# A change to a kernel

A Trainium2 kernel in raw Bass for eight cores. Each change is traced through the code before it is run; then its result is given, and at the end why.

## The inputs

From the reference program:

~~~python
kernel_name = 'mk_sandwich_d1_jaxref_1024_ee0b01'
def setup_inputs(seed: int = 0):
    np.random.seed(seed)
    _w = jnp.asarray
    def _L0_attn_setup():
        import jax, jax.numpy as jnp
        import numpy as np
        DIM = 1024
        def _circ_conv(x, key):
            D = x.shape[-1]
            return jnp.fft.irfft(jnp.fft.rfft(x, axis=-1) * jnp.fft.rfft(key), n=D, axis=-1)
        def _circ_corr(x, key):
            D = x.shape[-1]
            return jnp.fft.irfft(jnp.fft.rfft(x, axis=-1) * jnp.conj(jnp.fft.rfft(key)), n=D, axis=-1)
        key = jax.random.key(seed)
        k0, k1, k2 = jax.random.split(key, 3)
        B, T, D = (4, 2048, DIM)
        x = jax.random.normal(k0, (B, T, D), dtype=jnp.float32)
        bind_key = jax.random.normal(k1, (D,), dtype=jnp.float32) * 0.02
        unbind_key = jax.random.normal(k2, (D,), dtype=jnp.float32) * 0.02
        gate = jnp.ones((1,), dtype=jnp.float32)
        decay = jnp.asarray(0.9, dtype=jnp.float32)
        return {'x': x, 'bind_key': bind_key, 'unbind_key': unbind_key, 'gate': gate, 'decay': decay}
    _L0_attn_in = _L0_attn_setup()
    def _L0_ffn_setup():
        import jax, jax.numpy as jnp
        import numpy as np
        DIM = 1024
        HIDDEN = 3072
        SCALE = 1.0 / 127.0
        def _dequant(w_int, dtype):
            return w_int.astype(dtype) * jnp.asarray(SCALE, dtype)
        key = jax.random.key(seed)
        k_x, k_g, k_u, k_d = jax.random.split(key, 4)
        x = jax.random.normal(k_x, (4, 2048, DIM), dtype=jnp.float32)
        w_gate = jax.random.randint(k_g, (HIDDEN, DIM), -127, 128, dtype=jnp.int32)
        w_up = jax.random.randint(k_u, (HIDDEN, DIM), -127, 128, dtype=jnp.int32)
        w_down = jax.random.randint(k_d, (DIM, HIDDEN), -127, 128, dtype=jnp.int32)
        return {'x': x, 'w_gate': w_gate, 'w_up': w_up, 'w_down': w_down}
    _L0_ffn_in = _L0_ffn_setup()
    _d = {
        "L0_attn_x": _L0_attn_in["x"],
        "L0_attn_bind_key": _L0_attn_in["bind_key"],
        "L0_attn_unbind_key": _L0_attn_in["unbind_key"],
        "L0_attn_gate": _L0_attn_in["gate"],
        "L0_attn_decay": _L0_attn_in["decay"],
        "L0_ffn_w_gate": _L0_ffn_in["w_gate"],
        "L0_ffn_w_up": _L0_ffn_in["w_up"],
        "L0_ffn_w_down": _L0_ffn_in["w_down"],
    }
    _x0 = _d["L0_attn_x"]
    _d["L0_attn_x"] = jax.random.normal(jax.random.fold_in(jax.random.key(seed), 1), (8, 2048, 1024), dtype=_x0.dtype)
    del _x0
    return _d
~~~

## The kernel

This version passes the check below.

~~~python
import itertools
import numpy as np
from contextlib import ExitStack
import concourse.bass as bass
import concourse.mybir as mybir
from concourse.bass_utils import run_bass_kernel_spmd
F32 = mybir.dt.float32
F16 = mybir.dt.float16
BF16 = mybir.dt.bfloat16
I32 = mybir.dt.int32
AF = mybir.ActivationFunctionType
ALU = mybir.AluOpType
TN = 16
ND = 8
NH = 24
NSLOT = 4
EPS = 1e-5
INV_D = 1.0 / 1024.0
INV127 = 1.0 / 127.0
class Prog:
    def __init__(self, nc, es):
        self.nc, self.es = nc, es
        self.q = {k: [] for k in ("tensor", "vector", "scalar", "gpsimd", "sync")}
        self.sem, self.val, self.seen = {}, {}, {}
        for k in ("tensor", "vector", "scalar", "gpsimd"):
            self.new_sem(k)
    def new_sem(self, name):
        self.sem[name] = self.es.enter_context(self.nc.semaphore("s_" + name))
        self.val[name] = 0
    def wait(self, eng, *toks):
        for tok in toks:
            if tok is None:
                continue
            if isinstance(tok, list):
                self.wait(eng, *tok)
                continue
            name, v = tok
            if self.seen.get((eng, name), 0) >= v:
                continue
            self.seen[(eng, name)] = v
            self.q[eng].append(lambda e, s=self.sem[name], v=v: e.wait_ge(s, v))
    def put(self, eng, fn, *toks, sig=True):
        self.wait(eng, *toks)
        if not sig:
            self.q[eng].append(fn)
            return None
        self.val[eng] += 1
        self.q[eng].append(lambda e, f=fn, s=self.sem[eng]: f(e).then_inc(s, 1))
        return (eng, self.val[eng])
    def dma(self, eng, out, in_, name, *toks):
        if name not in self.sem:
            self.new_sem(name)
        self.wait(eng, *toks)
        self.val[name] += 16
        self.q[eng].append(lambda e, o=out, i=in_, s=self.sem[name]: e.dma_start(out=o, in_=i).then_inc(s, 16))
        return (name, self.val[name])
def build_nc():
    nc = bass.Bass("TRN2", target_bir_lowering=False)
    xin = nc.dram_tensor("xin", [TN, 128, 1024], F32, kind="ExternalInput")
    hki = nc.dram_tensor("hki", [128, 789], F32, kind="ExternalInput")
    csti = nc.dram_tensor("csti", [128, 256], F16, kind="ExternalInput")
    csei = nc.dram_tensor("csei", [128, 384], F16, kind="ExternalInput")
    cspi = nc.dram_tensor("cspi", [128, 512], F16, kind="ExternalInput")
    idni = nc.dram_tensor("idni", [128, 128], F16, kind="ExternalInput")
    scai = nc.dram_tensor("scai", [128, 2], F32, kind="ExternalInput")
    wgu = nc.dram_tensor("wgu", [NH, 128, 2048], I32, kind="ExternalInput")
    wdt = nc.dram_tensor("wdt", [128, NH * 1024], I32, kind="ExternalInput")
    out = nc.dram_tensor("out", [TN, 128, 1024], F32, kind="ExternalOutput")
    es = ExitStack()
    P = Prog(nc, es)
    top = [16512]
    def at(name, cols, dt, nbytes, off=None):
        if off is None:
            off = top[0]
            top[0] += (nbytes + 31) // 32 * 32
        return nc.alloc_sbuf_tensor_at(name, [128, cols], dt, offset=off), off
    X, XOFF = [], []
    for t in range(TN):
        h, o = at(f"x{t}", 1024, F32, 4096)
        X.append(h)
        XOFF.append(o)
    X2T, _ = at("x2t", 8192, F16, 16384)
    H, HOFF = [], []
    for e in range(NH):
        h, o = at(f"h{e}", 1024, F16, 2048)
        H.append(h)
        HOFF.append(o)
    WD, WDOFF = at("wd", NH * 1024, F16, NH * 2048)
    WGU, WOFF = [], []
    for i in range(3):
        wt, o = at(f"wgu{i}", 2048, F16, 4096)
        WGU.append(wt)
        WOFF.append(o)
    V, VOFF = [], []
    for i in range(2):
        h, o = at(f"v{i}", 1024, F32, 4096)
        V.append(h)
        VOFF.append(o)
    X2S, X2SOFF = at("x2s", 1024, F16, 2048)
    SIL = [at(f"sil{i}", 512, F16, 1024)[0] for i in range(2)]
    G, GOFF = at("g", 1408, BF16, 2816)
    PW, _ = at("pw", 512, F32, 2048)
    L, _ = at("l", 512, F16, 1024)
    IDN, _ = at("idn", 128, F16, 256)
    STA, _ = at("sta", 12 * 8, F32, 48 * 8)
    MV, _ = at("mv", 2 * TN, F32, 8 * TN)
    col = lambda n, w=TN: at(n, w, F32, 4 * w)[0]
    SCA, SIG, LND, S8 = col("sca", 2), col("sig", 1), col("lnd", 1), col("s8", 8)
    S8B = col("s8b", 8)
    Z, NHF, ONCE, HG = col("z", 1), col("nhf", 1), col("once", 1), col("hg", 1)
    R1, NB1 = col("r1"), col("nb1")
    SV, SW, SQV, R2, NC2 = col("sv"), col("sw"), col("sqv"), col("r2"), col("nc2")
    SX, SQX, R3, NB3 = col("sx"), col("sqx"), col("r3"), col("nb3")
    MA, TA, MB, TB, GF = col("ma"), col("ta"), col("mb"), col("tb"), col("gf")
    assert top[0] <= 229368, top[0]
    LF, _ = at("lf", 512, F32, 2048, HOFF[0])
    CST, _ = at("cst", 256, F16, 512, HOFF[1])
    CSE, _ = at("cse", 384, F16, 768, HOFF[1] + 512)
    HKF, _ = at("hkf", 789, F32, 3156, HOFF[2])
    WARM, _ = at("warm", 512, BF16, 1024, HOFF[5])
    HK, _ = at("hk", 789, BF16, 1578, HOFF[8])
    CSP, _ = at("csp", 512, F16, 1024, HOFF[9])
    WGU.append(at("wgu3", 2048, F16, 4096, HOFF[12])[0])
    XH = [[at(f"xh{c}_{i}", 1024, F16, 2048, HOFF[b + i])[0] for i in range(4)] for c, b in enumerate((20, 12, 20, 20))]
    ZT = [at(f"zt{c}", 4096, BF16, 8192, HOFF[b])[0] for c, b in enumerate((16, 8, 16, 16))]
    XT = [at(f"xt{i}", 1024, F16, 2048, HOFF[14 + i])[0] for i in range(2)]
    G32, _ = at("g32", 1024, F32, 4096, WDOFF + 5 * 8192)
    GP, _ = at("gp", 896, BF16, 1792, WDOFF + 5 * 8192 + 4096)
    GM, _ = at("gm", 896, BF16, 1792, WDOFF + 5 * 8192 + 4096 + 1792)
    G2, _ = at("g2", 1024, F32, 4096, WDOFF + 4 * 8192)
    JNK = [at(f"jnk{i}", 1024, BF16, 2048, HOFF[6 + i])[0] for i in range(2)]
    JNK.append(at("jnk2", 1024, BF16, 2048, X2SOFF)[0])
    X2S1, _ = at("x2s1", 1024, F16, 2048, HOFF[4])
    WP = [[at(f"wp{i}{j}", 2048, F16, 4096, o)[0] for j, o in enumerate(oo)]
          for i, oo in enumerate(((XOFF[0], XOFF[1]), (XOFF[2], XOFF[3]), (XOFF[7], HOFF[22])))]
    WPH, _ = at("wph", 8192, F16, 16384, HOFF[16])
    WS = [[at(f"ws{i}{j}", 1536, F16, 3072, XOFF[4] + 6144 * i + 3072 * j)[0] for j in range(2)] for i in range(2)]
    HB = H[0:22] + [at(f"hb{i}", 1024, F16, 2048, XOFF[2] + 2048 * i)[0] for i in range(2)]
    T2, T3, T4 = WGU[0], WGU[1], WGU[2]
    U1 = [at(f"u1{j}", 512, F32, 2048, o)[0] for j, o in enumerate((GOFF, VOFF[0]))]
    U2 = [at(f"u2{j}", 512, F32, 2048, o)[0] for j, o in enumerate((GOFF + 2048, VOFF[0] + 2048))]
    U3 = [at(f"u3{j}", 512, F32, 2048, o)[0] for j, o in enumerate((X2SOFF, VOFF[1]))]
    SILP = SIL + [at(f"silp{i}", 512, F16, 1024, VOFF[1] + 2048 + 1024 * i)[0] for i in range(2)]
    ps = lambda n, cols, dt: es.enter_context(nc.psum_tensor(n, [128, cols], dt))
    PA, PB, PC = ps("pa", 1024, F32), ps("pb", 1024, F32), ps("pc", 1024, F32)
    PS = ps("psc", 512, F32)
    PT = ps("pt", 1024, F16)
    ld_sca = P.dma("scalar", SCA[:], scai[:, :], "sca")
    ld_cst = P.dma("scalar", CST[:], csti[:, :], "cst")
    ld_x = []
    for t in range(TN):
        ld_x.append(P.dma("sync", X[t][:], xin[t, :, :], f"x{t}",
                          ld_x[t - 5] if t >= 5 else (ld_x[0] if t == 2 else None)))
        if t == 0:
            ld_hk = P.dma("sync", HKF[:], hki[:, :], "hk")
        if t == 1:
            ld_cse = P.dma("sync", CSE[:], csei[:, :], "cse")
        if t == 3:
            ld_csp = P.dma("sync", CSP[:], cspi[:, :], "csp")
            ld_idn = P.dma("sync", IDN[:], idni[:, :], "idn")
    ms_w = P.put("vector", lambda e: e.memset(WARM[:], 0.0))
    ms_nh = P.put("gpsimd", lambda e: e.memset(NHF[:], -0.5))
    ms_z = P.put("vector", lambda e: e.memset(Z[:], 0.0))
    free = {n: None for n in ("pa0", "pa1", "pb0", "pb1", "pc", "pc1", "ps", "pt")}
    def warm(n):
        for i in range(n):
            free["pb0"] = P.put("tensor", lambda e: e.matmul(
                PB[:, 0:512], WARM[:, 0:128], WARM[:], start=True, stop=True), ms_w, sig=(i == n - 1))
    def decay_chain():
        P.put("scalar", lambda e: e.activation(ONCE[:], NHF[:], AF.Exp, bias=0.0, scale=1.0), ms_nh)
        t = P.put("gpsimd", lambda e: e.tensor_scalar(LND[:], SCA[:, 0:1], -41.446532, -1.0, ALU.max, ALU.mult), ld_sca)
        t = P.put("scalar", lambda e: e.activation(SIG[:], LND[:], AF.Exp, bias=0.0, scale=1.0), t)
        t = P.put("scalar", lambda e: e.activation(LND[:], SIG[:], AF.Ln, bias=1.0, scale=1.0), t)
        tk["lf"] = P.put("scalar", lambda e: e.activation(
            LF[:, 0:128], CST[:, 0:128], AF.Exp, bias=0.0, scale=LND[:]), t, ld_cst)
    def key_cast():
        tk["hk"] = P.put("vector", lambda e: e.tensor_copy(HK[:], HKF[:]), ld_hk)
    def key_products(fc):
        for a in range(ND):
            tk[f"pg{fc}"] = P.put("tensor", lambda e, a=a: e.matmul(
                PC[:, 512 * fc:512 * fc + 512], HK[:, 135 * fc + a:135 * fc + a + 128],
                HK[:, 270 + a:270 + a + 512], start=(a == 0), stop=(a == ND - 1)),
                tk["hk"], sig=(a == ND - 1))
    tk = {}
    warm(28)
    st = [None] * TN
    ln1 = [None] * TN
    xh = [None] * TN
    scan = [[None] * ND for _ in range(4)]
    zt = [[None] * ND for _ in range(4)]
    s8 = [None] * 4
    retr = [None] * TN
    vv = [None] * TN
    sq = [None] * TN
    lna = [None] * TN
    x1 = [None] * TN
    c2 = [None] * TN
    sqx = [None] * TN
    ln2 = [None] * TN
    x2 = [None] * TN
    x2t = [None] * TN
    evt = [None] * TN
    def ln_stats(t):
        P.put("vector", lambda e: e.bn_stats(STA[:, 12 * (t % 8):12 * (t % 8) + 6], X[t][:, 0:512]), ld_x[t], sig=False)
        a = P.put("vector", lambda e: e.bn_stats(STA[:, 12 * (t % 8) + 6:12 * (t % 8) + 12], X[t][:, 512:1024]))
        st[t] = P.put("vector", lambda e: e.bn_aggr(MV[:, 2 * t:2 * t + 2], STA[:, 12 * (t % 8):12 * (t % 8) + 12]), a)
    def ts(dst, src, s1, s2, op0, op1, *toks):
        return P.put("gpsimd", lambda e: e.tensor_scalar(dst, src, s1, s2, op0, op1), *toks)
    def rpow(dst, src, s1, s2, op0, op1, *toks):
        a = ts(dst, src, s1, s2, op0, op1, *toks)
        return P.put("gpsimd", lambda e: e.tensor_tensor(dst, dst, NHF[:], ALU.pow), ms_nh, a)
    def ln1_small(t):
        c = slice(t, t + 1)
        a = rpow(R1[:, c], MV[:, 2 * t + 1:2 * t + 2], EPS, 1.0, ALU.add, ALU.mult, st[t])
        ln1[t] = ts(NB1[:, c], MV[:, 2 * t:2 * t + 1], R1[:, c], -1.0, ALU.mult, ALU.mult, a)
    def xhat(t, eng="gpsimd"):
        ch, i = t // 4, t % 4
        if eng == "scalar":
            xh[t] = P.put("scalar", lambda e: e.activation(
                XH[ch][i][:], X[t][:], AF.Identity, bias=NB1[:, t:t + 1], scale=R1[:, t:t + 1]), ln1[t])
        else:
            xh[t] = P.put("gpsimd", lambda e: e.tensor_scalar(
                XH[ch][i][:], X[t][:], R1[:, t:t + 1], NB1[:, t:t + 1], ALU.mult, ALU.add), ln1[t])
    xtmp = {}
    xf = [None] * TN
    def xhat2(t, eng="gpsimd"):
        if eng == "scalar":
            xtmp[t] = P.put("scalar", lambda e: e.activation(
                XT[t % 2][:], X[t][:], AF.Identity, bias=NB1[:, t:t + 1], scale=R1[:, t:t + 1]), ln1[t], xtmp.get(t % 2), scan[1])
        else:
            xtmp[t] = P.put("gpsimd", lambda e: e.tensor_scalar(
                XT[t % 2][:], X[t][:], R1[:, t:t + 1], NB1[:, t:t + 1], ALU.mult, ALU.add), ln1[t], xtmp.get(t % 2), scan[1])
    def xfold(t):
        ch, i = t // 4, t % 4
        old = scan[0] if ch == 2 else scan[2]
        P.put("vector", lambda e: e.tensor_tensor(
            XH[ch][i][:, 0:512], XT[t % 2][:, 0:512], XT[t % 2][:, 512:1024], ALU.add), xtmp[t], old, sig=False)
        xh[t] = xtmp[t % 2] = P.put("vector", lambda e: e.tensor_tensor(
            XH[ch][i][:, 512:1024], XT[t % 2][:, 0:512], XT[t % 2][:, 512:1024], ALU.subtract))
    def xhat_half(half, eng):
        lo, hi = 512 * half, 512 * half + 512
        if eng == "scalar":
            tok = P.put("scalar", lambda e: e.activation(
                XH[0][0][:, lo:hi], X[0][:, lo:hi], AF.Identity, bias=NB1[:, 0:1], scale=R1[:, 0:1]), ln1[0])
        else:
            tok = P.put("gpsimd", lambda e: e.tensor_scalar(
                XH[0][0][:, lo:hi], X[0][:, lo:hi], R1[:, 0:1], NB1[:, 0:1], ALU.mult, ALU.add), ln1[0])
        xh[0] = [xh[0], tok]
    def scan_mm(ch, d, bank, key):
        for sg in range(4):
            scan[ch][d] = P.put("tensor", lambda e, sg=sg: e.matmul(
                bank[:, 128 * sg:512], XH[ch][sg][:, 128 * d:128 * d + 128], L[:, 0:512 - 128 * sg],
                start=(sg == 0), stop=(sg == 3), skip_group_check=True),
                tk["l"], tk["l2"], xh[4 * ch + sg], free[key], sig=(sg == 3))
    def scan_ev(ch, d, bank, key):
        dst = ZT[ch][:, 512 * d:512 * d + 512]
        old = retr[3] if ch == 2 else (retr[11] if ch == 3 else None)
        zt[ch][d] = P.put("vector", lambda e: e.scalar_tensor_tensor(
            dst, PW[:], S8[:, d:d + 1], bank[:], ALU.mult, ALU.add), scan[ch][d], tk["pw"], s8[ch - 1], old)
        free[key] = zt[ch][d]
        if None not in zt[ch] and ch < 3:
            s8_op(ch, zt[ch])
    def s8_op(ch, toks):
        s8[ch] = P.put("vector", lambda e: e.tensor_copy(
            S8[:].rearrange("p (d o) -> p d o", o=1),
            ZT[ch][:].rearrange("p (d t) -> p d t", d=ND)[:, :, 511:512]), toks)
        if ch == 1:
            a = P.put("vector", lambda e: e.tensor_tensor(S8B[:, 0:4], S8[:, 0:4], S8[:, 4:8], ALU.add), s8[1])
            b = P.put("vector", lambda e: e.tensor_tensor(S8B[:, 4:8], S8[:, 0:4], S8[:, 4:8], ALU.subtract))
            s8[1] = P.put("vector", lambda e: e.tensor_copy(S8[:], S8B[:]), a, b)
    z0 = {}
    def scan_first():
        for d in range(ND):
            z0["mm"] = P.put("tensor", lambda e, d=d: e.matmul(
                PA[:, 128 * d:128 * d + 128], XH[0][0][:, 128 * d:128 * d + 128], L[:, 0:128],
                start=True, stop=True), tk["l"], xh[0], sig=(d == ND - 1))
    def zero_ev(half, eng):
        dst = ZT[0][:].rearrange("p (d t) -> p d t", d=ND)[:, 4 * half:4 * half + 4, 0:128]
        src = PA[:].rearrange("p (d t) -> p d t", d=ND)[:, 4 * half:4 * half + 4, :]
        if eng == "scalar":
            tok = P.put("scalar", lambda e: e.activation(dst, src, AF.Identity, bias=0.0, scale=1.0), z0["mm"])
        else:
            tok = P.put("vector", lambda e: e.tensor_copy(dst, src), z0["mm"])
        free[f"pa{half}"] = z0[half] = tok
    def scan_next(d):
        bank, key = SR[d % 5]
        for sg in range(4):
            lo, off = (0, 128) if sg == 0 else (128 * sg - 128, 0)
            scan[0][d] = P.put("tensor", lambda e, sg=sg, lo=lo, off=off: e.matmul(
                bank[:, lo:384], XH[0][sg][:, 128 * d:128 * d + 128], L[:, off:off + 384 - lo],
                start=(sg == 0), stop=(sg == 3), skip_group_check=True),
                tk["l"], tk["l2"], xh[sg], free[key], sig=(sg == 3))
    def next_ev(d, eng):
        bank, key = SR[d % 5]
        dst = ZT[0][:, 512 * d + 128:512 * d + 512]
        if eng == "scalar":
            zt[0][d] = P.put("scalar", lambda e: e.activation(dst, bank[:, 0:384], AF.Identity, bias=0.0, scale=1.0), scan[0][d])
        else:
            zt[0][d] = P.put("vector", lambda e: e.tensor_copy(dst, bank[:, 0:384]), scan[0][d])
        free[key] = zt[0][d]
    def retr_mm(t, fc, pair, keys):
        ch, i = t // 4, t % 4
        for a in range(ND):
            off = (512 * fc - 128 * a) % 1024
            retr[t] = P.put("tensor", lambda e, a=a, off=off: e.matmul(
                pair[:, 512 * fc:512 * fc + 512], ZT[ch][:, 512 * a + 128 * i:512 * a + 128 * i + 128],
                G[:, off:off + 512], start=(a == 0), stop=(a == ND - 1)),
                z0[a // 4] if t == 0 else zt[ch][a], tk['gr'], tk['g1'], [free[k] for k in keys], sig=(a == ND - 1))
    def retr2_mm(t):
        ch, i = t // 4, t % 4
        for a in range(ND):
            g, off, lo = (GP, 384 - 128 * a, 0) if a < 4 else (GM, 896 - 128 * a, 512)
            retr[t] = P.put("tensor", lambda e, a=a, g=g, off=off, lo=lo: e.matmul(
                PC[:, lo:lo + 512], ZT[ch][:, 512 * a + 128 * i:512 * a + 128 * i + 128],
                g[:, off:off + 512], start=(a % 4 == 0), stop=(a % 4 == 3)),
                zt[ch][a], tk["gp"], free["pc"], free["pc1"], sig=(a == ND - 1))
    def v2_op(t):
        v, r1 = V[t % 2], R1[:, t:t + 1]
        p, q = PC[:, 0:512], PC[:, 512:1024]
        a = [P.put("vector", lambda e, lo=lo: e.scalar_tensor_tensor(
            v[:, lo:lo + 512], X[t][:, lo:lo + 512], r1, p, ALU.mult, ALU.add), retr[t], ln1[t], x1[t - 2])
            for lo in (0, 512)]
        b = P.put("vector", lambda e: e.scalar_tensor_tensor(
            v[:, 0:512], q, 1.0, v[:, 0:512], ALU.mult, ALU.add, accum_out=SV[:, t:t + 1]), a[0])
        c = P.put("vector", lambda e: e.scalar_tensor_tensor(
            v[:, 512:1024], q, -1.0, v[:, 512:1024], ALU.mult, ALU.add, accum_out=SW[:, t:t + 1]), a[1])
        vv[t] = [b, c]
        free["pc"] = free["pc1"] = c
        sv2[t] = P.put("gpsimd", lambda e: e.tensor_tensor(SV[:, t:t + 1], SV[:, t:t + 1], SW[:, t:t + 1], ALU.add), b, c)
    sv2 = {}
    def v_op(t, pair, keys):
        vv[t] = P.put("vector", lambda e: e.scalar_tensor_tensor(
            V[t % 2][:], X[t][:], R1[:, t:t + 1], pair[:], ALU.mult, ALU.add, accum_out=SV[:, t:t + 1]),
            retr[t], ln1[t], x1[t - 2] if t >= 2 else None)
        for k in keys:
            free[k] = vv[t]
    jtok = [None, None, None]
    jseq = []
    def junk(t):
        i = len(jseq) % 2 if t < 8 else 2
        jseq.append(i)
        return i, JNK[i]
    def sq_op(t):
        i, jnk = junk(t)
        jtok[i] = sq[t] = P.put("scalar", lambda e: e.activation(
            jnk[:], V[t % 2][:], AF.Square, bias=NB1[:, t:t + 1], scale=1.0, accum_out=SQV[:, t:t + 1]),
            vv[t], ln1[t], x2t[6] if t >= 8 else None, jtok[i])
    def lna_pre(t):
        c = slice(t, t + 1)
        a = ts(MA[:, c], SV[:, c], INV_D, NB1[:, c], ALU.mult, ALU.add, vv[t], sv2.get(t))
        lna[t] = ts(TA[:, c], MA[:, c], MA[:, c], EPS, ALU.mult, ALU.subtract, a)
    def lna_post(t):
        c = slice(t, t + 1)
        lna[t] = rpow(R2[:, c], SQV[:, c], INV_D, TA[:, c], ALU.mult, ALU.subtract, lna[t], sq[t])
    def x1_op(t):
        x1[t] = P.put("vector", lambda e: e.scalar_tensor_tensor(
            X[t][:], V[t % 2][:], R2[:, t:t + 1], X[t][:], ALU.mult, ALU.add, accum_out=SX[:, t:t + 1]),
            lna[t], sq[t])
    def sqx_op(t):
        i, jnk = junk(t)
        jtok[i] = sqx[t] = P.put("scalar", lambda e: e.activation(
            jnk[:], X[t][:], AF.Square, bias=MV[:, 2 * t:2 * t + 1], scale=-1.0, accum_out=SQX[:, t:t + 1]), x1[t], jtok[i])
    def ln2_pre(t):
        c = slice(t, t + 1)
        a = ts(MB[:, c], SX[:, c], INV_D, MV[:, 2 * t:2 * t + 1], ALU.mult, ALU.subtract, x1[t])
        ln2[t] = ts(TB[:, c], MB[:, c], MB[:, c], EPS, ALU.mult, ALU.subtract, a)
    def ln2_post(t):
        c = slice(t, t + 1)
        a = rpow(R3[:, c], SQX[:, c], INV_D, TB[:, c], ALU.mult, ALU.subtract, ln2[t], sqx[t])
        ln2[t] = ts(NB3[:, c], SX[:, c], -INV_D, R3[:, c], ALU.mult, ALU.mult, a)
    def c2_small(t):
        c = slice(t, t + 1)
        c2[t] = ts(NC2[:, c], SV[:, c], INV_D, R2[:, c], ALU.mult, ALU.mult, lna[t])
    ORD2 = (8, 12, 9, 13, 10, 14, 11, 15)
    def x2_buf(t):
        return X2S1 if (t < 8 and t % 2 == 1) else X2S
    def x2_op(t):
        if t < 8:
            old = x2t[t - 2] if t >= 2 else None
        else:
            i = ORD2.index(t)
            old = x2t[ORD2[i - 1]] if i else sqx[15]
        x2[t] = P.put("scalar", lambda e: e.activation(
            x2_buf(t)[:], X[t][:], AF.Identity, bias=NB3[:, t:t + 1], scale=R3[:, t:t + 1]), ln2[t], old)
    def x2t_mm(t):
        for d in range(ND):
            x2t[t] = P.put("tensor", lambda e, d=d: e.transpose(
                PT[:, 128 * d:128 * d + 128], x2_buf(t)[:, 128 * d:128 * d + 128], IDN[:]),
                x2[t], ld_idn, free["pt"], sig=(d == ND - 1))
    def evt_op(t, eng, *toks):
        dst = X2T[:].rearrange("p (d t) -> p d t", d=ND)[:, :, 128 * (t % 8):128 * (t % 8) + 128]
        src = PT[:].rearrange("p (d t) -> p d t", d=ND)
        if eng == "scalar":
            evt[t] = P.put("scalar", lambda e: e.activation(dst, src, AF.Identity, bias=0.0, scale=1.0), x2t[t], *toks)
        else:
            evt[t] = P.put("vector", lambda e: e.tensor_copy(dst, src), x2t[t], *toks)
        free["pt"] = evt[t]
    def wslot(e):
        return (0, 1, 2, 3)[e % 4] if e < 12 else e % 3
    wload = {}
    wprev = {}
    last = {}
    for e in range(NH):
        wprev[e] = last.get(wslot(e))
        last[wslot(e)] = e
    upend = {}
    def load_w(e, *toks):
        i = wslot(e)
        wload[e] = P.dma("gpsimd", WGU[i][:], wgu[e, :, :], f"wg{i}", upend.get(wprev[e]), *toks)
    wd_tok = []
    def load_wd(i):
        old = tk["gp"] if i == 4 else (retr[15] if i == 5 else None)
        wd_tok.append(P.dma("gpsimd", WD[:, 4096 * i:4096 * i + 4096], wdt[:, 4096 * i:4096 * i + 4096], f"wd{i}", old))
    silt = [None, None]
    ht = {}
    dn_end = {}
    gu_end = {}
    def gu_bank(n):
        return ((PA, "pa0", "pa1"), (PB, "pb0", "pb1"))[n % 2]
    def gu_mm(n, e, c, half):
        s = wslot(e)
        ten, k0, k1 = gu_bank(n)
        ev = [evt[4 * c + i] for i in range(4)]
        for d in range(ND):
            tok = P.put("tensor", lambda e_, d=d: e_.matmul(
                ten[:, 512 * half:512 * half + 512], WGU[s][:, 1024 * half + 128 * d:1024 * half + 128 * d + 128],
                X2T[:, 1024 * d + 512 * c:1024 * d + 512 * c + 512], start=(d == 0), stop=(d == ND - 1)),
                wload[e], ev, free[(k0, k1)[half]], sig=(d == ND - 1))
        upend[e] = gu_end[(n, half)] = tok
    def silu_op(n):
        ten, k0, _ = gu_bank(n)
        free[k0] = silt[n % 2] = P.put("scalar", lambda e_: e_.activation(
            SIL[n % 2][:], ten[:, 0:512], AF.Silu, bias=Z[:], scale=INV127), gu_end[(n, 0)], silt[n % 2])
    def h_op(n, e, c):
        ten, _, k1 = gu_bank(n)
        ht[(0, e, c)] = silt[n % 2] = free[k1] = P.put("vector", lambda e_: e_.scalar_tensor_tensor(
            H[e][:, 512 * c:512 * c + 512], SIL[n % 2][:], INV127 * INV127, ten[:, 512:1024], ALU.mult, ALU.mult),
            silt[n % 2], gu_end[(n, 1)])
    def products(n, e, c, half):
        gu_mm(n, e, c, half)
        if half == 0:
            silu_op(n)
        else:
            h_op(n, e, c)
    def order():
        for c in range(2):
            for e in range(NSLOT):
                yield e, c
        for e in range(NSLOT, NH):
            for c in range(2):
                yield e, c
    SR = [(PA[:, 0:512], "pa0"), (PA[:, 512:1024], "pa1"), (PS[:], "ps"), (PC[:, 0:512], "pc"), (PC[:, 512:1024], "pc1")]
    RP = [(PB, ["pb0", "pb1"]), (PC, ["pc", "pc1"])]
    PLAN = """
    dc0 st0 ln0 hc0 gm0 lm0 xz1:P xz0:A st1 sf0 gm1 gs0 ln1 zf1:A zf0:D gb0 le0 xh1:P st2 gs1 ln2 xh2:A st3 gc0
    ra0 ln3 rb0 pw0 xh3:P st4 st5 ln4 sn0 sn2 en0:D sn1 ln5 en2:A st7 sn5 en1:A sn7 xh4:A sn3 xh5:P sn4 en3:D en5:A sn6
    en4:D ln7 en6:A st6 en7:A ra1 xh7:A s80 vv0 ln6 st8 rb1 lp0 sq0 xh6:A ra2 la0 vv1 xo0 rb2 lp1 sq1
    wl1 wl0 sx0 sm2 vv2 la1 sm0 sm1 wl2 xo1 ra3 sq2 mp0 lt0 em1 rb3 em2 lp2 em0 xt0 sm5 la2 vv3 sm3 sx1 sm4
    tr0 lp3 em4 ev0:A em3 mp1 xo2 sq3 lt1 sm6 sm7 em6 la3 xt1 em7 mp2 em5 sx2 ra5 lt2 xo3 rb5 tr1 ev1:D mp3
    sx3 ra4 vv5 xt2 lt3 st10 rb4 sq5 lp5 xt3 ra7 la5 vv4 wl3 xo5 tr2 lp4 sq4 ra6 ev2:D sx5 la4 rb6 mp5 xo4
    lt5 tr3 rb7 sx4 ev3:D mp4 vv6 xt5 ga0 lt4 vv7 sq6 up0 st11 lp7 xt4 lp6 ga1 st9 sq7 la6 si0 tr4 xo6 la7
    up1 xo7 mp6 sx6 ga2 ev4:D sx7 lt6 hh0 tr5 up2 ev5:D mp7 xt6 lt7 si1 tr6 cc0 ga3 ev6:D xt7 hh1 si2 tr7
    ln11 up3 hh2 ev7:A si3 xh11:P ga4 hh3 ln10 up4 gf0 si4 ga5 wl4 hh4 xf11 ln8 ln9 up5 si5 ga6 wl5 hh5 xh8:P
    xh9:A up6 si6 xf8 xh10:P ga7 wl6 hh6 xf9 up7 si7 wl7 hh7 xf10
    """
    def const(name, tok):
        tk[name] = tok
    def gate_strip(fc):
        tk[f"g{fc}"] = P.put("scalar", lambda e: e.activation(
            G[:, 512 * fc:512 * fc + 512], PC[:, 512 * fc:512 * fc + 512], AF.Identity, bias=0.0, scale=SCA[:, 1:2]),
            tk[f"pg{fc}"])
    def strip_copy():
        free["pc"] = free["pc1"] = tk["g32"] = P.put("vector", lambda e: e.tensor_copy(G32[:], PC[:]), tk["g0"], tk["g1"])
    def strip_fold():
        hg = P.put("gpsimd", lambda e: e.tensor_scalar(HG[:], SCA[:, 1:2], 0.5, None, ALU.mult), ld_sca)
        a = P.put("vector", lambda e: e.tensor_tensor(G2[:, 0:512], G32[:, 0:512], G32[:, 512:1024], ALU.add), tk["g32"])
        b = P.put("vector", lambda e: e.tensor_tensor(G2[:, 512:1024], G32[:, 0:512], G32[:, 512:1024], ALU.subtract))
        a = P.put("scalar", lambda e: e.activation(GP[:, 384:896], G2[:, 0:512], AF.Identity, bias=0.0, scale=HG[:]), hg, a)
        b = P.put("scalar", lambda e: e.activation(GM[:, 384:896], G2[:, 512:1024], AF.Identity, bias=0.0, scale=HG[:]), b)
        tk["gp"] = [b, P.put("vector", lambda e: e.tensor_copy(GP[:, 0:384], GP[:, 512:896]), a),
                    P.put("vector", lambda e: e.tensor_scalar(GM[:, 0:384], GM[:, 512:896], -1.0, None, ALU.mult), b)]
    slots8 = list(itertools.islice(order(), 8))
    ops = {
        "st": lambda t, g: ln_stats(t),
        "ln": lambda t, g: ln1_small(t),
        "xh": lambda t, g: xhat(t, g) if t < 8 else xhat2(t, g),
        "xf": lambda t, g: xfold(t),
        "gc": lambda t, g: strip_copy(),
        "gf": lambda t, g: strip_fold(),
        "xz": lambda t, g: xhat_half(t, g),
        "hc": lambda t, g: key_cast(),
        "gm": lambda t, g: key_products(t),
        "dc": lambda t, g: decay_chain(),
        "gs": lambda t, g: gate_strip(t),
        "gb": lambda t, g: const("gr", P.put("vector", lambda e: e.tensor_copy(G[:, 1024:1408], G[:, 0:384]), tk["g0"])),
        "lm": lambda t, g: const("l", P.put("vector", lambda e: e.tensor_tensor(
            L[:, 0:128], LF[:, 0:128], CST[:, 128:256], ALU.mult), tk["lf"])),
        "le": lambda t, g: const("l2", P.put("scalar", lambda e: e.activation(
            L[:, 128:512], CSE[:], AF.Exp, bias=0.0, scale=LND[:]), ld_cse)),
        "pw": lambda t, g: const("pw", P.put("scalar", lambda e: e.activation(
            PW[:], CSP[:], AF.Exp, bias=0.0, scale=LND[:]), ld_csp)),
        "sf": lambda t, g: scan_first(),
        "zf": lambda t, g: zero_ev(t, g),
        "sn": lambda d, g: scan_next(d),
        "en": lambda d, g: next_ev(d, g),
        "s8": lambda t, g: s8_op(0, zt[0]),
        "sm": lambda d, g: scan_mm(1, d, *SR[d % 3]),
        "em": lambda d, g: scan_ev(1, d, *SR[d % 3]),
        "ra": lambda t, g: retr_mm(t, 0, *RP[t % 2]),
        "rb": lambda t, g: retr_mm(t, 1, *RP[t % 2]),
        "vv": lambda t, g: v_op(t, *RP[t % 2]),
        "sq": lambda t, g: sq_op(t),
        "lp": lambda t, g: lna_pre(t),
        "la": lambda t, g: lna_post(t),
        "xo": lambda t, g: x1_op(t),
        "sx": lambda t, g: sqx_op(t),
        "mp": lambda t, g: ln2_pre(t),
        "lt": lambda t, g: ln2_post(t),
        "xt": lambda t, g: x2_op(t),
        "tr": lambda t, g: x2t_mm(t),
        "ev": lambda t, g: evt_op(t, g),
        "cc": lambda t, g: [c2_small(i) for i in range(8)],
        "wl": lambda e, g: load_w(e, scan[1] if e == 3 else None),
        "ga": lambda n, g: gu_mm(n, *slots8[n], 0),
        "up": lambda n, g: gu_mm(n, *slots8[n], 1),
        "si": lambda n, g: silu_op(n),
        "hh": lambda n, g: h_op(n, *slots8[n]),
    }
    ENG = {"D": "vector", "A": "scalar", "P": "gpsimd", "": None}
    for word in PLAN.split():
        word, _, g = word.partition(":")
        ops[word[:2]](int(word[2:]), ENG[g])
    work = {}
    def put_at(n, half, fn):
        work.setdefault((n, half), []).append(fn)
    SB = [(PC[:, 0:512], "pc"), (PC[:, 512:1024], "pc1"), (PS[:], "ps")]
    def scan_item(ch, d):
        b, key = SB[d % 3]
        scan_mm(ch, d, b, key)
        scan_ev(ch, d, b, key)
    def retr_item(t):
        retr2_mm(t)
        v2_op(t)
        sq_op(t)
        lna_pre(t)
        lna_post(t)
    n = 8
    for ch in (2, 3):
        for d in range(ND):
            put_at(n + d // 2, d % 2, lambda ch=ch, d=d: scan_item(ch, d))
        n += 4
        for t in range(4 * ch, 4 * ch + 4):
            put_at(n, 1, lambda t=t: retr_item(t))
            put_at(n + 1, 1, lambda t=t: x1_op(t))
            put_at(n + 2, 0, lambda t=t: (sqx_op(t), ln2_pre(t), ln2_post(t), c2_small(t)))
            n += 2
    for t in range(12, 16):
        put_at(8 + (t - 12), 0, lambda t=t: (ln_stats(t), ln1_small(t)))
        put_at(12 + 2 * (t - 12), 0, lambda t=t: xhat2(t))
        put_at(13 + 2 * (t - 12), 0, lambda t=t: xfold(t))
    def after(e, c):
        if c == 1:
            for f in range(NSLOT, NH):
                if wprev[f] == e and f not in wload:
                    load_w(f)
            if e in (3, 6, 9, 12, 15, 18):
                load_wd(len(wd_tok))
    for n, (e, c) in enumerate(order()):
        for half in range(2):
            if n >= 8:
                products(n, e, c, half)
            if half == 1:
                after(e, c)
            for fn in work.pop((n, half), []):
                fn()
    dnp = [(PC, ["pc", "pc1"]), (PA, ["pa0", "pa1"]), (PB, ["pb0", "pb1"])]
    fin = [None] * TN
    obuf = [None, None]
    store = []
    def down(hf, tl):
        t = 8 * hf + tl
        pair, keys = dnp[tl % 3]
        c = tl // 4
        ends = []
        for fc in range(2):
            for e in range(NH):
                tok = P.put("tensor", lambda e_, fc=fc, e=e: e_.matmul(
                    pair[:, 512 * fc:512 * fc + 512], (H, HB)[hf][e][:, 128 * tl:128 * tl + 128],
                    WD[:, 1024 * e + 512 * fc:1024 * e + 512 * fc + 512], start=(e == 0), stop=(e == NH - 1)),
                    ht[(hf, e, c)], wd_tok[e // 4], [free[k] for k in keys], sig=(e == NH - 1))
            ends.append(tok)
            if hf == 0 and fc == 0:
                x2t_mm(ORD2[tl])
                evt_op(ORD2[tl], "scalar", dn_start)
                if tl % 2 == 1:
                    token_sums(tl // 2)
        dn_end[(hf, tl)] = ends[1]
        P.put("vector", lambda e: e.bn_stats(STA[:, 12 * (t % 8):12 * (t % 8) + 6], pair[:, 0:512]), ends[0], sig=False)
        a = P.put("vector", lambda e: e.bn_stats(STA[:, 12 * (t % 8) + 6:12 * (t % 8) + 12], pair[:, 512:1024]), ends[1])
        a = P.put("vector", lambda e: e.bn_aggr(MV[:, 2 * t:2 * t + 2], STA[:, 12 * (t % 8):12 * (t % 8) + 12]), a)
        s = slice(t, t + 1)
        b = rpow(R1[:, s], MV[:, 2 * t + 1:2 * t + 2], EPS, 1.0, ALU.add, ALU.mult, a)
        g = ts(GF[:, s], MV[:, 2 * t:2 * t + 1], R1[:, s], NC2[:, s], ALU.mult, ALU.add, b, c2[t])
        o = V[tl % 2]
        for lo, hi in (((0, 512), (512, 1024)) if t == TN - 1 else ((0, 1024),)):
            y = P.put("scalar", lambda e, lo=lo, hi=hi: e.activation(
                o[:, lo:hi], pair[:, lo:hi], AF.Identity, bias=0.0, scale=R1[:, s]), b, obuf[tl % 2])
            fin[t] = P.put("vector", lambda e, lo=lo, hi=hi: e.scalar_tensor_tensor(
                X[t][:, lo:hi], o[:, lo:hi], GF[:, s], X[t][:, lo:hi], ALU.subtract, ALU.add), y, g)
            store.append(P.dma("sync", out[t, :, lo:hi], X[t][:, lo:hi], f"st{t}_{lo}", fin[t]))
        for k in keys:
            free[k] = y
        obuf[tl % 2] = fin[t]
    tsum = [None] * 4
    def token_sums(i):
        x2t3 = X2T[:].rearrange("p (d t) -> p d t", d=ND)
        blk = lambda r, c: x2t3[:, 4 * r:4 * r + 4, 512 * c + 128 * i:512 * c + 128 * i + 128]
        tv = lambda T: T[:].rearrange("p (d t) -> p d t", d=4)[:, :, 128 * i:128 * i + 128]
        sub = lambda dst, a, b, *toks: P.put("vector", lambda e: e.tensor_tensor(dst, a, b, ALU.subtract), *toks)
        t3 = sub(tv(T3), blk(1, 1), blk(0, 1), evt[8 + i], evt[12 + i], dn_start)
        t1 = sub(blk(0, 1), blk(0, 1), blk(0, 0), t3)
        t2 = sub(tv(T2), blk(1, 1), blk(0, 1), t1)
        tsum[i] = sub(tv(T4), blk(1, 0), tv(T2), t2)
    wpair = {}
    pend = {}
    ssum = {}
    def load_pair(k, *toks):
        for j in range(2):
            if k == 2:
                dst = WPH[:].rearrange("p (b c) -> p b c", c=1024)[:, 4 * j:4 * j + 4, 0:512]
                src = wgu[2 * k + j, :, :].rearrange("p (b c) -> p b c", c=512)
            else:
                dst, src = WP[k % 3][j][:], wgu[2 * k + j, :, :]
            wpair[(k, j)] = P.dma("gpsimd", dst, src, f"wp{k % 3}{j}", pend.get(k - 3), *toks)
    def wcol(k, j, col, n):
        if k == 2:
            o = 1024 * (4 * j + col // 512) + col % 512
            return WPH[:, o:o + n]
        return WP[k % 3][j][:, col:col + n]
    def weight_sums(k, *toks, ms=(0, 1)):
        tt = lambda dst, a, b, op, *tk_: P.put("gpsimd", lambda e: e.tensor_tensor(dst, a, b, op), *tk_)
        for m in ms:
            S = WS[k % 2][m]
            a11, a12 = (wcol(k, 0, 1024 * m + 512 * i, 512) for i in range(2))
            a21, a22 = (wcol(k, 1, 1024 * m + 512 * i, 512) for i in range(2))
            s1 = tt(S[:, 0:512], a21, a22, ALU.add, wpair[(k, 0)], wpair[(k, 1)], pend.get(k - 2), *toks)
            s2 = tt(S[:, 512:1024], S[:, 0:512], a11, ALU.subtract, s1)
            s3 = tt(a21, a11, a21, ALU.subtract, s1)
            ssum[(k, m)] = [s3, tt(S[:, 1024:1536], a12, S[:, 512:1024], ALU.subtract, s2)]
    BK = {"pa0": PA[:, 0:512], "pa1": PA[:, 512:1024], "pb0": PB[:, 0:512], "pb1": PB[:, 512:1024],
          "pc": PC[:, 0:512], "pc1": PC[:, 512:1024], "ps": PS[:]}
    ring = ["pb0", "pb1", "ps", "pc", "pc1", "pa0", "pa1"]
    silp = [None] * 4
    use = {}
    UPS = INV127 * INV127
    def block(k, m, p, key, first, fin_):
        S = WS[k % 2][m]
        raw = {1: (0, 0), 2: (0, 512), 4: (1, 512), 7: (1, 0)}.get(p)
        col = {5: 0, 6: 512, 3: 1024}.get(p)
        mv = {1: (X2T, 1024, 0), 2: (X2T, 1024, 4096), 3: (X2T, 1024, 4608), 4: (T4, 512, 0), 5: (X2T, 1024, 512),
              6: (T2, 512, 0), 7: (T3, 512, 0)}[p]
        need = [wpair[(k, 0)], wpair[(k, 1)], evt[8:12] if p in (1, 2) else (evt[12:16] if p == 3 else tsum),
                ssum[(k, m)] if p in (3, 5, 6, 7) else None]
        for d in range(4):
            w = S[:, col + 128 * d:col + 128 * d + 128] if raw is None else wcol(k, raw[0], 1024 * m + raw[1] + 128 * d, 128)
            tok = P.put("tensor", lambda e, d=d, w=w: e.matmul(
                BK[key], w, mv[0][:, mv[1] * d + mv[2]:mv[1] * d + mv[2] + 512], start=(first and d == 0),
                stop=(fin_ and d == 3), skip_group_check=True), need, free[key], sig=(d == 3))
        return tok
    def part(name, m, dst, bank, src, *toks):
        return P.put("vector", lambda e: e.scalar_tensor_tensor(
            dst[:], BK[bank], (1.0, UPS)[m], src[:], ALU.mult, ALU.add), *toks)
    def copy1(m, bank, tok):
        return P.put("scalar", lambda e: e.activation(
            U1[m][:], BK[bank], AF.Identity, bias=0.0, scale=(1.0, UPS)[m]), tok, use.get(("u1", m)))
    def silu_part(i, src, tok):
        silp[i] = P.put("scalar", lambda e: e.activation(
            SILP[i][:], src, AF.Silu, bias=Z[:], scale=INV127), tok, use.get(("sil", i)))
        return silp[i]
    late = []
    def h_part(i, k, r, c, src, tok):
        ht[(1, 2 * k + r, c)] = use[("sil", i)] = P.put("vector", lambda e: e.tensor_tensor(
            HB[2 * k + r][:, 512 * c:512 * c + 512], SILP[i][:], src[:], ALU.mult),
            silp[i], tok, dn_end[(0, 4 * c + 3)], pend.get(k - 1))
        return ht[(1, 2 * k + r, c)]
    def pair(k):
        a, b, c = [None, None], [None, None], [None, None]
        p1, p6, p5, u1, u2, u3 = ([None, None] for _ in range(6))
        c22, c12, c21 = ([None, None] for _ in range(3))
        for m in range(2):
            a[m], b[m], c[m] = ring.pop(0), ring.pop(0), ring.pop(0)
            p1[m] = block(k, m, 1, a[m], True, False)
            u1[m] = copy1(m, a[m], p1[m])
            p6[m] = block(k, m, 6, b[m], True, False)
            u2[m] = part("u2", m, U2[m], b[m], U1[m], p6[m], u1[m], use.get(("u2", m)))
            if m == 0:
                p5[0] = block(k, 0, 5, c[0], True, False)
                while late:
                    late.pop(0)()
        free[a[0]] = u1[0]
        p = block(k, 0, 2, a[0], False, True)
        free[a[0]] = silu_part(0, BK[a[0]], p)
        free[b[0]] = u2[0]
        p = block(k, 0, 7, b[0], False, False)
        u3[0] = part("u3", 0, U3[0], b[0], U1[0], p, use.get(("u3", 0)))
        free[b[0]] = u3[0]
        c22[0] = part("c22", 0, U3[0], c[0], U3[0], p5[0], u3[0])
        free[c[0]] = c22[0]
        use[("u3", 0)] = silu_part(1, U3[0][:], c22[0])
        p5[1] = block(k, 1, 5, c[1], True, False)
        free[a[1]] = u1[1]
        p2 = block(k, 1, 2, a[1], False, True)
        free[b[1]] = u2[1]
        p = block(k, 1, 7, b[1], False, False)
        u3[1] = part("u3", 1, U3[1], b[1], U1[1], p, use.get(("u3", 1)))
        free[b[1]] = u3[1]
        c22[1] = part("c22", 1, U3[1], c[1], U3[1], p5[1], u3[1])
        free[c[1]] = c22[1]
        ht[(1, 2 * k, 0)] = use[("sil", 0)] = free[a[1]] = P.put("vector", lambda e: e.scalar_tensor_tensor(
            HB[2 * k][:, 0:512], SILP[0][:], UPS, BK[a[1]], ALU.mult, ALU.mult),
            silp[0], p2, dn_end[(0, 3)], pend.get(k - 1))
        for m in range(2):
            p3 = block(k, m, 3, c[m], False, True)
            c12[m] = part("c12", m, U2[m], c[m], U2[m], p3, u2[m])
            free[c[m]] = c12[m]
            p4 = block(k, m, 4, b[m], False, True)
            c21[m] = part("c21", m, U1[m], b[m], U1[m], p4, u3[m])
            free[b[m]] = c21[m]
            if m == 0:
                use[("u2", 0)] = silu_part(2, U2[0][:], c12[0])
                use[("u1", 0)] = silu_part(3, U1[0][:], c21[0])
        pend[k] = p4
        ring.extend([a[0], a[1], c[0], b[0], c[1], b[1]])
        def rest():
            use[("u1", 1)] = h_part(3, k, 1, 0, U1[1], c21[1])
            use[("u2", 1)] = h_part(2, k, 0, 1, U2[1], c12[1])
            use[("u3", 1)] = h_part(1, k, 1, 1, U3[1], c22[1])
        late.append(rest)
    dn_start = upend[NH - 1]
    x2_op(ORD2[0])
    for tl in range(8):
        down(0, tl)
        if tl < 7:
            x2_op(ORD2[tl + 1])
        if tl in (3, 4):
            load_pair(tl - 3, store[2 * tl - 6], store[2 * tl - 5])
        if tl == 5:
            load_pair(2, dn_end[(0, 3)])
            weight_sums(0, store[4], ms=(0,))
        if tl == 6:
            weight_sums(0, store[4], store[5], ms=(1,))
    for m in range(2):
        use[("u1", m)], use[("u2", m)], use[("u3", m)] = (x2t[15], x2t[15], x2t[15]) if m == 0 else (fin[6], fin[6], fin[7])
        use[("sil", 2 + m)] = fin[7]
    for k in range(NH // 2):
        if k == 0:
            weight_sums(1, store[5], store[6])
        pair(k)
        if k + 3 < NH // 2:
            load_pair(k + 3, [dn_end[(0, 7)], store[7]] if k + 3 == 5 else None)
        if k + 2 < NH // 2:
            weight_sums(k + 2)
    late.pop(0)()
    obuf[0] = [use[("u1", 1)], use[("u2", 1)]]
    obuf[1] = use[("u3", 1)]
    for tl in range(8):
        down(1, tl)
    P.wait("sync", store)
    with nc.Block() as block:
        @block.sync
        def _(e):
            for f in P.q["sync"]:
                f(e)
        @block.gpsimd
        def _(e):
            for f in P.q["gpsimd"]:
                f(e)
        @block.vector
        def _(e):
            for f in P.q["vector"]:
                f(e)
        @block.scalar
        def _(e):
            for f in P.q["scalar"]:
                f(e)
        @block.tensor
        def _(e):
            for f in P.q["tensor"]:
                f(e)
    es.close()
    return nc
def kernel(L0_attn_x, L0_attn_bind_key, L0_attn_unbind_key, L0_attn_gate, L0_attn_decay,
           L0_ffn_w_gate, L0_ffn_w_up, L0_ffn_w_down):
    x = np.ascontiguousarray(np.asarray(L0_attn_x), dtype=np.float32)
    b = np.asarray(L0_attn_bind_key)
    u = np.asarray(L0_attn_unbind_key)
    gate = np.asarray(L0_attn_gate).reshape(1)
    decay = np.asarray(L0_attn_decay).reshape(())
    wg = np.asarray(L0_ffn_w_gate)
    wu = np.asarray(L0_ffn_w_up)
    wd = np.asarray(L0_ffn_w_down)
    q = np.arange(128)[:, None]
    n = np.arange(135)[None, :]
    hki = np.ascontiguousarray(np.concatenate(
        [u[(8 * q + n) % 1024], u[(8 * q + n + 512) % 1024], b[(8 * q + np.arange(519)[None, :]) % 1024]], axis=1))
    jj = np.arange(512)[None, :]
    csti = np.ascontiguousarray(np.concatenate(
        [-np.maximum(jj - q, 0)[:, :128], jj[:, :128] >= q], axis=1).astype(np.float16))
    csei = np.ascontiguousarray((q - jj)[:, 128:].astype(np.float16))
    cspi = np.ascontiguousarray(np.broadcast_to(-jj - 1, (128, 512)).astype(np.float16))
    idni = np.eye(128, dtype=np.float16)
    scai = np.ascontiguousarray(np.concatenate(
        [np.broadcast_to(decay, (128, 1)), np.broadcast_to(gate, (128, 1))], axis=1).astype(np.float32))
    wgt = wg.reshape(NH, 128, ND, 128).transpose(0, 3, 2, 1).reshape(NH, 128, 1024)
    wut = wu.reshape(NH, 128, ND, 128).transpose(0, 3, 2, 1).reshape(NH, 128, 1024)
    wgu_h = np.ascontiguousarray(np.concatenate([wgt, wut], axis=2))
    wdt = np.ascontiguousarray(wd.T.reshape(NH, 128, 1024).transpose(1, 0, 2).reshape(128, NH * 1024))
    nc = build_nc()
    in_maps = []
    for c in range(8):
        in_maps.append(dict(
            xin=x[c].reshape(TN, 128, 1024), hki=hki, csti=csti, csei=csei, cspi=cspi, idni=idni, scai=scai,
            wgu=wgu_h, wdt=wdt,
        ))
    res = run_bass_kernel_spmd(nc, in_maps, core_ids=list(range(8)))
    return np.stack([res.results[c]["out"].reshape(2048, 1024) for c in range(8)], axis=0)
~~~

## The check

Each version is built for the chip and then run in the instruction-level simulator with its race detector on. The run must end, and the outputs must be finite and agree with the reference within bounds. A version can fail by a data race, a semaphore race, a deadlock, NaN or inf, wrong values, a read of memory that it has not written, or a refusal by the build. The simulator fills memory that was never written with NaN and refuses most reads of bytes that still belong to an earlier tile.

## Change 1, to the kernel above

~~~diff
--- before.py
+++ after.py
@@ -582,11 +582,11 @@
         pair, keys = dnp[tl % 3]
         c = tl // 4
         ends = []
-        for fc in range(2):
+        for fc, (lo, hi) in enumerate(((0, 512), (512, 1024)) if t < TN - 1 else ((0, 512), (512, 768), (768, 1024))):
             for e in range(NH):
-                tok = P.put("tensor", lambda e_, fc=fc, e=e: e_.matmul(
-                    pair[:, 512 * fc:512 * fc + 512], (H, HB)[hf][e][:, 128 * tl:128 * tl + 128],
-                    WD[:, 1024 * e + 512 * fc:1024 * e + 512 * fc + 512], start=(e == 0), stop=(e == NH - 1)),
+                tok = P.put("tensor", lambda e_, lo=lo, hi=hi, e=e: e_.matmul(
+                    pair[:, lo:hi], (H, HB)[hf][e][:, 128 * tl:128 * tl + 128],
+                    WD[:, 1024 * e + lo:1024 * e + hi], start=(e == 0), stop=(e == NH - 1), skip_group_check=True),
                     ht[(hf, e, c)], wd_tok[e // 4], [free[k] for k in keys], sig=(e == NH - 1))
             ends.append(tok)
             if hf == 0 and fc == 0:
@@ -594,20 +594,26 @@
                 evt_op(ORD2[tl], "scalar", dn_start)
                 if tl % 2 == 1:
                     token_sums(tl // 2)
-        dn_end[(hf, tl)] = ends[1]
-        P.put("vector", lambda e: e.bn_stats(STA[:, 12 * (t % 8):12 * (t % 8) + 6], pair[:, 0:512]), ends[0], sig=False)
-        a = P.put("vector", lambda e: e.bn_stats(STA[:, 12 * (t % 8) + 6:12 * (t % 8) + 12], pair[:, 512:1024]), ends[1])
-        a = P.put("vector", lambda e: e.bn_aggr(MV[:, 2 * t:2 * t + 2], STA[:, 12 * (t % 8):12 * (t % 8) + 12]), a)
+        dn_end[(hf, tl)] = ends[-1]
+        if t < TN - 1:
+            P.put("vector", lambda e: e.bn_stats(STA[:, 12 * (t % 8):12 * (t % 8) + 6], pair[:, 0:512]), ends[0], sig=False)
+            a = P.put("vector", lambda e: e.bn_stats(STA[:, 12 * (t % 8) + 6:12 * (t % 8) + 12], pair[:, 512:1024]), ends[1])
+            a = P.put("vector", lambda e: e.bn_aggr(MV[:, 2 * t:2 * t + 2], STA[:, 12 * (t % 8):12 * (t % 8) + 12]), a)
+        else:
+            for j in range(4):
+                a = P.put("vector", lambda e, j=j: e.bn_stats(STA[:, 6 * j:6 * j + 6], pair[:, 256 * j:256 * j + 256]),
+                          fin[t - 6], ends[max(j - 1, 0)])
+            a = P.put("vector", lambda e: e.bn_aggr(MV[:, 2 * t:2 * t + 2], STA[:, 0:24]), a)
         s = slice(t, t + 1)
         b = rpow(R1[:, s], MV[:, 2 * t + 1:2 * t + 2], EPS, 1.0, ALU.add, ALU.mult, a)
         g = ts(GF[:, s], MV[:, 2 * t:2 * t + 1], R1[:, s], NC2[:, s], ALU.mult, ALU.add, b, c2[t])
         o = V[tl % 2]
-        for lo, hi in (((0, 512), (512, 1024)) if t == TN - 1 else ((0, 1024),)):
+        for lo, hi in (((0, 512), (512, 768), (768, 1024)) if t == TN - 1 else ((0, 1024),)):
             y = P.put("scalar", lambda e, lo=lo, hi=hi: e.activation(
                 o[:, lo:hi], pair[:, lo:hi], AF.Identity, bias=0.0, scale=R1[:, s]), b, obuf[tl % 2])
             fin[t] = P.put("vector", lambda e, lo=lo, hi=hi: e.scalar_tensor_tensor(
                 X[t][:, lo:hi], o[:, lo:hi], GF[:, s], X[t][:, lo:hi], ALU.subtract, ALU.add), y, g)
-            store.append(P.dma("sync", out[t, :, lo:hi], X[t][:, lo:hi], f"st{t}_{lo}", fin[t]))
+            store.append(P.dma("scalar" if lo == 768 else "sync", out[t, :, lo:hi], X[t][:, lo:hi], f"st{t}_{lo}", fin[t]))
         for k in keys:
             free[k] = y
         obuf[tl % 2] = fin[t]
~~~

### Trace

1. The diff, hunk by hunk, all inside `down(hf, tl)`.
- Hunk 1: the matmul loop runs over `(lo, hi)` ranges. For t = 15 there are three groups: 0:512, 512:768, 768:1024. `skip_group_check=True` is added for all tiles. It touches `pair`, `WD`, `ends` and semaphore `tensor`.
- Hunk 2a: `dn_end` takes `ends[-1]`.
- Hunk 2b: for t = 15, four `bn_stats` of 256 columns write `STA[:, 0:24]`, waiting on `fin[t - 6]` and `ends[max(j - 1, 0)]`. One `bn_aggr` reads `STA[:, 0:24]`.
- Hunk 2c: the evacuation of t = 15 has three pieces, with semaphores `st15_0`, `st15_512`, `st15_768`.
- Hunk 2d: the store with `lo == 768` is issued from the scalar queue.

2. Tiles t = 0..14. The ranges are (0, 512) and (512, 1024), so `pair[:, lo:hi]` and `WD[:, 1024 * e + lo:1024 * e + hi]` equal the old slices. `ends` has two entries, so `ends[-1]` is `ends[1]`. The branch `t < TN - 1` repeats the old three lines. For these tiles the instruction stream and every token value are unchanged.

3. Banks for t = 15. Here hf = 1 and tl = 7, so `dnp[7 % 3]` is `dnp[1]`, that is `(PA, ["pa0", "pa1"])`. `PA` is `ps("pa", 1024, F32)`, 4096 bytes per partition. The PSUM total is 3 × 4096 + 2048 + 2048 = 16384 bytes, all eight banks, and every tensor is a whole number of banks. The Trainium skill, page "PSUM — Partial Sum Buffer", gives a bank as 2 KiB, or 512 fp32 columns. Columns 0:512 are therefore one bank (call it A0) and columns 512:1024 the next (A1). Group 0 writes A0. Groups 1 (512:768) and 2 (768:1024) both write A1, on all 128 partitions and so all four quadrants.

4. Accumulation flags. Does `start=(e == 0)` of group 2 spoil group 1? Group 1 issues e = 0..23 into 512:768, and only then group 2 issues e = 0 into 768:1024. The same page states that matmuls start and complete in program order, and that a first matmul clears the written-bits of the bank but not the data. Group 1 has no matmul after that clear, so its sums stay intact. Group 2 overwrites at e = 0 and adds for e = 1..23. The `WD` slice for e = 23 in group 2 is 24320:24576, which ends exactly at `NH * 1024`. Operand shapes are [128, 128] and [128, 256]. The values of the products are right.

5. Tokens. With `sig=(e == NH - 1)`, each group increments `tensor` once. Let n be the value after group 0. Then `ends` = [n, n+1, n+2]. The waits of the four statistics are:
- j = 0 reads 0:256 (A0) and waits on `ends[0]` = n.
- j = 1 reads 256:512 (A0) and waits on `ends[0]` = n, already seen.
- j = 2 reads 512:768 (A1) and waits on `ends[1]` = n+1.
- j = 3 reads 768:1024 (A1) and waits on `ends[2]` = n+2.
By address, each read follows the group that writes its columns.

6. Does any read share a bank with a running matmul group? Reads j = 0 and j = 1 touch A0 while TensorE writes A1, which is a different bank. Read j = 3 comes after the last matmul into A1. Read j = 2 is the open case. It starts once `tensor` reaches n+1. What holds back group 2 at that point? Its waits are `ht[(hf, e, c)]`, `wd_tok[e // 4]` and `[free[k] for k in keys]`. These are the same tokens that groups 0 and 1 passed, so `P.wait` drops them at `if self.seen.get((eng, name), 0) >= v: continue`. `free["pa1"]` is reassigned only at `for k in keys: free[k] = y`, after all matmuls are queued. Group 2 thus carries no wait on any vector token from this call. In the other direction, j = 2 does not wait on n+2, and `fin[t - 6]` is a vector token of tile 9. The VectorE read of A1 columns 512:768 and the 24 TensorE writes to A1 columns 768:1024 have no order either way.

7. Is that overlap a fault with disjoint columns? The Trainium skill, page "PSUM — Partial Sum Buffer", states that two engines on one bank and quadrant collide even at different addresses, and that guards must be per bank and quadrant. Both accesses cover all four quadrants of A1. The overlap is also the likely schedule. Reads j = 0 and j = 1 are released at n and have the whole of group 1 in which to finish, so VectorE stands at the wait for n+1 when group 2 begins its 24 matmuls. In the old code the read of `pair[:, 512:1024]` waited on the end of every write to A1. This is a PSUM bank conflict, new with this change.

8. `STA[:, 0:24]`. These columns are the slots of t % 8 = 0 and 1, last used by tiles 8 and 9. Their `bn_aggr` reads lead through `rpow` and `y` to `fin[8]` and `fin[9]`. `fin[t - 6]` is `fin[9]`, a later value on the vector semaphore than `fin[8]`, and j = 0 is given it. VectorE has already waited for later values of its own semaphore, at the `bn_aggr` of tiles 10 to 14, so `P.wait` drops that token and the reuse is closed by those waits. All 24 columns are written by the four statistics before `bn_aggr`, which waits on `a`, the vector count after j = 3. That count needs all four increments. The chunks are of equal size, 256 each, and 24 columns lie inside the 96 of `STA`.

9. Evacuation pieces. Each `y` waits on `b`, which follows `bn_aggr`, hence j = 3, hence n+2. The ScalarE reads of `PA` come after all matmuls and all VectorE reads of `PA`. `fin[t]` reads `o` and `X[t]` in SBUF only, and the three ranges tile 0:1024 without overlap. `obuf[1]` still guards `V[1]` against tile 13.

10. The scalar-queue store. It waits on `fin[15]` of the third piece, which waits on the third `y`, queued earlier on scalar, so no cycle forms. ScalarE is a legal DMA issuer and is already used for `ld_sca`. `st15_768` is a fresh semaphore with one increment of 16, and its token joins `store`, which `P.wait("sync", store)` awaits. The indexed uses `store[0]` to `store[7]` refer to the first half and do not shift. One more semaphore stays below the 256 on the core, of which some are reserved.

11. Weighing. Steps 2, 4, 8, 9 and 10 close, and nothing printed points to a build refusal, a hang or unwritten memory. The one fault is in steps 6 and 7: `bn_stats` with j = 2 reads bank A1 after `ends[1]` only, while group 2 writes the same bank with nothing ordering the two. The missing order holds on every schedule. A pass would need the detector to judge PSUM by bytes alone. The forecast is a data race in the form of a PSUM bank conflict on the upper bank of `PA`, in the last call of `down`.

Verdict before the run: it fails with a data race (chance of passing: 10 in 100).

### Result

The version failed with a data race.

~~~text
PsumBankConflict: PSUM bank conflict (core 0): DVE READ(pa) and the earlier PE WRITE(pa) both use PSUM bank 1, partitions 0-31, and nothing orders them: the earlier instruction is PE instruction #2729 and engine DVE is only synchronized with PE instructions through #2708.
Prior Instruction I-5759 :  PE Matmult out=[dt.float32@pa_set+768:[[1024, 128], [1, 256]]] in=[dt.float16@wd_84_set+21248:[[24576, 128], [1, 256]], dt.float16@h20_80_set+896:[[1024, 128], [1, 128]]] start_tensor_calc=False stop_tensor_calc=False tile_size=(128, 128) tile_position=(0, 0) 
Current Instruction I-2081 : DVE BNStats out=[dt.float32@sta_97_set+12:[[96, 128], [1, 6]]] in=[dt.float32@pa_set+512:[[1024, 128], [1, 256]]]  update:S[s_vector]++1
~~~

## Trying a fix

Steps 6 and 7 found this. `pa_set+512` with `sta_97_set+12` is the j = 2 read; the write at `pa_set+768` with `h20` is group 2, e = 20. PE #2708 ends group 1. Group 2 needs another bank: `PS` is idle, and moving there keeps the early read.

~~~diff
--- before.py
+++ after.py
@@ -581,4 +581,5 @@
         t = 8 * hf + tl
         pair, keys = dnp[tl % 3]
+        acc = lambda lo, hi: PS[:, 0:hi - lo] if lo == 768 else pair[:, lo:hi]
         c = tl // 4
         ends = []
@@ -586,7 +587,7 @@
             for e in range(NH):
                 tok = P.put("tensor", lambda e_, lo=lo, hi=hi, e=e: e_.matmul(
-                    pair[:, lo:hi], (H, HB)[hf][e][:, 128 * tl:128 * tl + 128],
+                    acc(lo, hi), (H, HB)[hf][e][:, 128 * tl:128 * tl + 128],
                     WD[:, 1024 * e + lo:1024 * e + hi], start=(e == 0), stop=(e == NH - 1), skip_group_check=True),
-                    ht[(hf, e, c)], wd_tok[e // 4], [free[k] for k in keys], sig=(e == NH - 1))
+                    ht[(hf, e, c)], wd_tok[e // 4], [free[k] for k in keys + ["ps"] * (lo == 768)], sig=(e == NH - 1))
             ends.append(tok)
             if hf == 0 and fc == 0:
@@ -602,5 +603,5 @@
         else:
             for j in range(4):
-                a = P.put("vector", lambda e, j=j: e.bn_stats(STA[:, 6 * j:6 * j + 6], pair[:, 256 * j:256 * j + 256]),
+                a = P.put("vector", lambda e, j=j: e.bn_stats(STA[:, 6 * j:6 * j + 6], acc(256 * j, 256 * j + 256)),
                           fin[t - 6], ends[max(j - 1, 0)])
             a = P.put("vector", lambda e: e.bn_aggr(MV[:, 2 * t:2 * t + 2], STA[:, 0:24]), a)
@@ -611,5 +612,5 @@
         for lo, hi in (((0, 512), (512, 768), (768, 1024)) if t == TN - 1 else ((0, 1024),)):
             y = P.put("scalar", lambda e, lo=lo, hi=hi: e.activation(
-                o[:, lo:hi], pair[:, lo:hi], AF.Identity, bias=0.0, scale=R1[:, s]), b, obuf[tl % 2])
+                o[:, lo:hi], acc(lo, hi), AF.Identity, bias=0.0, scale=R1[:, s]), b, obuf[tl % 2])
             fin[t] = P.put("vector", lambda e, lo=lo, hi=hi: e.scalar_tensor_tensor(
                 X[t][:, lo:hi], o[:, lo:hi], GF[:, s], X[t][:, lo:hi], ALU.subtract, ALU.add), y, g)
~~~

Group 2 now writes `PS`, so the j = 2 read of `pa` follows every write to its bank. The matmul is given the token `free["ps"]`, the last read left by the `pair` calls; no `down` tile used `PS` before. The j = 3 statistics and the third evacuation piece read `PS` after the group ends. PSUM space does not grow. What remains is a fault hidden behind the first, in the four-chunk `bn_aggr` or the scalar-queue store; both look sound. Chance of passing: 91 in 100.

The patched version passed the check.

The run confirms the patch, which was not run on a chip: with group 2 in `PS`, all waits, reads and values hold. It cures the fault and gives up nothing of the change: the j = 2 read still starts at `ends[1]`. The token listed, `free["ps"]`, stands for the order that reusing the bank needs; `P.wait` drops it here, since TensorE has already waited for later values. The four-chunk `bn_aggr` and the scalar-queue store passed with it. No printed line shows another place to mend.

## Why change 1 failed

The deciding rule is the one in the Trainium skill, page "PSUM — Partial Sum Buffer": accesses by two engines to one bank and quadrant must be ordered, even on disjoint columns. Before the change, the read of `pair[:, 512:1024]` waited on the end of the only group in that bank.

By that page a chip is harmed where the two overlap: the collision raises an error and readers mostly get wrong data (not run on a chip).

The trace in hindsight. The forecast was right, and steps 6 and 7 decided it. Step 3 supplied the bank boundary at column 512.

The timing in step 7, with VectorE already at the wait when group 2 begins, is not confirmed: the message names the write with e = 20 as the earlier of the two, which suggests that the read came late in that group. The fault does not rest on that timing.

The message settles the doubt in step 11: between two engines, the detector judges PSUM by bank and partitions, not by bytes. The `STA` columns and the waits cleared in step 8 and the store line cleared in step 10 stand unchanged in the patched version; of the `bn_stats` line only the input differs. Step 4's claim that group 1's sums survive group 2's first matmul in the same bank is not confirmed by a run: the failing run reports only the conflict, and the patched version separates the two groups.

To carry over. When a matmul output is split into groups narrower than 512 fp32 columns so that a reader can start early, map each group to its PSUM bank. Check that no VectorE or ScalarE access shares a bank and quadrant with a matmul group that it is not ordered with.
